# Running-maximum path of phase A: the Pool difference buffer, the per-tile reduce and the accumulator, under the unrolled step loop

A Trainium2 kernel in raw Bass, reviewed for correctness before it was run.

## The reference

~~~python
import numpy as np
import jax
import jax.numpy as jnp
def _softmax(x, axis=-1):
    return jax.nn.softmax(x, axis=axis)
def _gelu(x):
    return jax.nn.gelu(x, approximate=True)
def _silu(x):
    return jax.nn.silu(x)
def _sigmoid(x):
    return jax.nn.sigmoid(x)
def _layernorm(x, axis=-1, eps=1e-5):
    m = jnp.mean(x, axis=axis, keepdims=True)
    v = jnp.var(x, axis=axis, keepdims=True)
    return (x - m) / jnp.sqrt(v + eps)
def _scatter_add(tgt, idx, src, axis=0):
    return tgt.at[idx].add(src)
def _segment_sum(src, seg, n):
    return jax.ops.segment_sum(src, seg, n)
kernel_name = 'mk_conv_seq_d4_conv_nchw16_8d143f'
def setup_inputs(seed: int = 0):
    np.random.seed(seed)
    _w = jnp.asarray
    def _rec_inputs():
        import jax
        import jax.numpy as jnp
        _gk = jax.random.key(seed)
        x = -7.109e-05 + 0.9999 * jax.random.normal(jax.random.fold_in(_gk, 1), (8, 16, 512, 512), jnp.float32)
        return x
    x = _rec_inputs()
    def _L0_conv_setup():
        import jax, jax.numpy as jnp
        import numpy as np
        def _conv2d_same(x, w, b):
            y = jax.lax.conv_general_dilated(x, w, window_strides=(1, 1), padding=((1, 1), (1, 1)), dimension_numbers=('NCHW', 'OIHW', 'NCHW'))
            return y + b[None, :, None, None]
        key = jax.random.key(seed)
        ks = jax.random.split(key, 5)
        B, C, H, W = (16, 16, 512, 512)
        K = 3
        bound = float(np.sqrt(1.0 / (C * K * K)))
        x = jax.random.normal(ks[0], (B, C, H, W), dtype=jnp.float32)
        w1 = jax.random.uniform(ks[1], (C, C, K, K), minval=-bound, maxval=bound, dtype=jnp.float32)
        b1 = jax.random.uniform(ks[2], (C,), minval=-bound, maxval=bound, dtype=jnp.float32)
        w2 = jax.random.uniform(ks[3], (C, C, K, K), minval=-bound, maxval=bound, dtype=jnp.float32)
        b2 = jax.random.uniform(ks[4], (C,), minval=-bound, maxval=bound, dtype=jnp.float32)
        return {'x': x, 'w1': w1, 'b1': b1, 'w2': w2, 'b2': b2}
    _L0_conv_all = _L0_conv_setup()
    _L0_conv_in = {k: v for k, v in _L0_conv_all.items() if k in ('w1', 'b1', 'w2', 'b2', )}
    del _L0_conv_all
    def _L1_conv_setup():
        import jax, jax.numpy as jnp
        import numpy as np
        def _conv2d_same(x, w, b):
            y = jax.lax.conv_general_dilated(x, w, window_strides=(1, 1), padding=((1, 1), (1, 1)), dimension_numbers=('NCHW', 'OIHW', 'NCHW'))
            return y + b[None, :, None, None]
        key = jax.random.key(seed)
        ks = jax.random.split(key, 5)
        B, C, H, W = (16, 16, 512, 512)
        K = 3
        bound = float(np.sqrt(1.0 / (C * K * K)))
        x = jax.random.normal(ks[0], (B, C, H, W), dtype=jnp.float32)
        w1 = jax.random.uniform(ks[1], (C, C, K, K), minval=-bound, maxval=bound, dtype=jnp.float32)
        b1 = jax.random.uniform(ks[2], (C,), minval=-bound, maxval=bound, dtype=jnp.float32)
        w2 = jax.random.uniform(ks[3], (C, C, K, K), minval=-bound, maxval=bound, dtype=jnp.float32)
        b2 = jax.random.uniform(ks[4], (C,), minval=-bound, maxval=bound, dtype=jnp.float32)
        return {'x': x, 'w1': w1, 'b1': b1, 'w2': w2, 'b2': b2}
    _L1_conv_all = _L1_conv_setup()
    _L1_conv_in = {k: v for k, v in _L1_conv_all.items() if k in ('w1', 'b1', 'w2', 'b2', )}
    del _L1_conv_all
    def _L2_conv_setup():
        import jax, jax.numpy as jnp
        import numpy as np
        WL = 8
        LOSS_TH = 10.0
        BIT = 8
        def _round(x):
            return jnp.round(x)
        def part_quant1(x, mx, bitwidth, en=1):
            if en == 1:
                lsb = 2.0 ** (_round(jnp.log2(mx / 2.0 ** (bitwidth - 1))) + 1.0)
            else:
                lsb = 2.0 ** (_round(jnp.log2(mx / 2.0 ** bitwidth)) + 1.0)
            return _round(x / lsb) * lsb
        key = jax.random.key(seed)
        x = jax.random.normal(key, (1, 16, 1024, 1024), dtype=jnp.float32)
        return {'x': x}
    _L2_conv_all = _L2_conv_setup()
    _L2_conv_in = {k: v for k, v in _L2_conv_all.items() if k in ()}
    del _L2_conv_all
    def _L3_conv_setup():
        import jax, jax.numpy as jnp
        import numpy as np
        def _conv2d_same(x, w, b):
            y = jax.lax.conv_general_dilated(x, w, window_strides=(1, 1), padding=((1, 1), (1, 1)), dimension_numbers=('NCHW', 'OIHW', 'NCHW'))
            return y + b[None, :, None, None]
        key = jax.random.key(seed)
        ks = jax.random.split(key, 5)
        B, C, H, W = (16, 16, 512, 512)
        K = 3
        bound = float(np.sqrt(1.0 / (C * K * K)))
        x = jax.random.normal(ks[0], (B, C, H, W), dtype=jnp.float32)
        w1 = jax.random.uniform(ks[1], (C, C, K, K), minval=-bound, maxval=bound, dtype=jnp.float32)
        b1 = jax.random.uniform(ks[2], (C,), minval=-bound, maxval=bound, dtype=jnp.float32)
        w2 = jax.random.uniform(ks[3], (C, C, K, K), minval=-bound, maxval=bound, dtype=jnp.float32)
        b2 = jax.random.uniform(ks[4], (C,), minval=-bound, maxval=bound, dtype=jnp.float32)
        return {'x': x, 'w1': w1, 'b1': b1, 'w2': w2, 'b2': b2}
    _L3_conv_all = _L3_conv_setup()
    _L3_conv_in = {k: v for k, v in _L3_conv_all.items() if k in ('w1', 'b1', 'w2', 'b2', )}
    del _L3_conv_all
    return {
        "x": x,
        "L0_conv_w1": _L0_conv_in["w1"],
        "L0_conv_b1": _L0_conv_in["b1"],
        "L0_conv_w2": _L0_conv_in["w2"],
        "L0_conv_b2": _L0_conv_in["b2"],
        "L1_conv_w1": _L1_conv_in["w1"],
        "L1_conv_b1": _L1_conv_in["b1"],
        "L1_conv_w2": _L1_conv_in["w2"],
        "L1_conv_b2": _L1_conv_in["b2"],
        "L3_conv_w1": _L3_conv_in["w1"],
        "L3_conv_b1": _L3_conv_in["b1"],
        "L3_conv_w2": _L3_conv_in["w2"],
        "L3_conv_b2": _L3_conv_in["b2"],
    }
def reference(x, L0_conv_w1, L0_conv_b1, L0_conv_w2, L0_conv_b2, L1_conv_w1, L1_conv_b1, L1_conv_w2, L1_conv_b2, L3_conv_w1, L3_conv_b1, L3_conv_w2, L3_conv_b2):
    import jax
    import jax.numpy as jnp
    def _L0_conv_ref(x, w1, b1, w2, b2):
        import jax, jax.numpy as jnp
        import numpy as np
        def _conv2d_same(x, w, b):
            y = jax.lax.conv_general_dilated(x, w, window_strides=(1, 1), padding=((1, 1), (1, 1)), dimension_numbers=('NCHW', 'OIHW', 'NCHW'))
            return y + b[None, :, None, None]
        out = _conv2d_same(x, w1, b1)
        out = jax.nn.relu(out)
        out = _conv2d_same(out, w2, b2)
        return out + x
    def _L1_conv_ref(x, w1, b1, w2, b2):
        import jax, jax.numpy as jnp
        import numpy as np
        def _conv2d_same(x, w, b):
            y = jax.lax.conv_general_dilated(x, w, window_strides=(1, 1), padding=((1, 1), (1, 1)), dimension_numbers=('NCHW', 'OIHW', 'NCHW'))
            return y + b[None, :, None, None]
        out = _conv2d_same(x, w1, b1)
        out = jax.nn.relu(out)
        out = _conv2d_same(out, w2, b2)
        return out + x
    def _L2_conv_ref(x):
        import jax, jax.numpy as jnp
        import numpy as np
        WL = 8
        LOSS_TH = 10.0
        BIT = 8
        def _round(x):
            return jnp.round(x)
        def part_quant1(x, mx, bitwidth, en=1):
            if en == 1:
                lsb = 2.0 ** (_round(jnp.log2(mx / 2.0 ** (bitwidth - 1))) + 1.0)
            else:
                lsb = 2.0 ** (_round(jnp.log2(mx / 2.0 ** bitwidth)) + 1.0)
            return _round(x / lsb) * lsb
        B, N, H, W = x.shape
        wl = WL
        Wb, Hb = (W // wl, H // wl)
        x_left = jnp.pad(x[..., :W - 1], ((0, 0), (0, 0), (0, 0), (1, 0)))
        xc = x - x_left
        In_max = jnp.abs(xc).max()
        x1 = part_quant1(xc, In_max, BIT, en=1)
        b = x1.reshape(B, N, H, Wb, wl).transpose(0, 1, 3, 2, 4)
        c = b.reshape(B, N, Wb, Hb, wl, wl).transpose(0, 2, 3, 1, 4, 5)
        d = c.reshape(B, Wb, Hb, N, wl * wl).transpose(0, 1, 2, 4, 3)[0]
        d1 = jnp.swapaxes(d, -1, -2)
        a1 = d1[:, :, 0:1, :]
        a2 = d1[:, :, 1:2, :]
        a3 = jnp.ones_like(a1)
        a_base = jnp.concatenate([a1, a2, a3], axis=2)
        flat = ((a1.max(-1) - a1.min(-1)).squeeze(-1) < 1e-06) & ((a2.max(-1) - a2.min(-1)).squeeze(-1) < 1e-06)
        ATA = jnp.einsum('whik,whjk->whij', a_base, a_base)
        det = jnp.linalg.det(ATA)
        eye3 = jnp.eye(3, dtype=x.dtype)
        ATA = jnp.where((det == 0)[..., None, None], eye3, ATA)
        ATA_inv = jnp.linalg.inv(ATA)
        base = ATA_inv @ a_base
        p = base @ d
        r = jnp.swapaxes(a_base, -1, -2) @ p
        r1 = part_quant1(jnp.swapaxes(r, -1, -2), In_max, BIT, en=1)
        loss_sum = ((d1 - r1) ** 2).sum(-1)
        rr = jnp.where((loss_sum <= LOSS_TH)[..., None], r1, d1)
        rr = jnp.where(flat[:, :, None, None], d1, rr)
        rr = rr.reshape(Wb, Hb, N, wl, wl).transpose(2, 1, 3, 0, 4).reshape(N, H, W)[None]
        return rr + x_left
    def _L3_conv_ref(x, w1, b1, w2, b2):
        import jax, jax.numpy as jnp
        import numpy as np
        def _conv2d_same(x, w, b):
            y = jax.lax.conv_general_dilated(x, w, window_strides=(1, 1), padding=((1, 1), (1, 1)), dimension_numbers=('NCHW', 'OIHW', 'NCHW'))
            return y + b[None, :, None, None]
        out = _conv2d_same(x, w1, b1)
        out = jax.nn.relu(out)
        out = _conv2d_same(out, w2, b2)
        return out + x
    def _gn(v, G=8, eps=1e-5):
        B_, C_, H_, W_ = v.shape
        g = v.reshape(B_, G, C_ // G, H_, W_)
        m = jnp.mean(g, axis=(2, 3, 4), keepdims=True)
        s = jnp.var(g, axis=(2, 3, 4), keepdims=True)
        return ((g - m) / jnp.sqrt(s + eps)).reshape(v.shape)
    def _ln_c(v, eps=1e-6):
        m = jnp.mean(v, axis=1, keepdims=True)
        s = jnp.var(v, axis=1, keepdims=True)
        return (v - m) / jnp.sqrt(s + eps)
    def _ln_t(v, eps=1e-5):
        m = jnp.mean(v, axis=-1, keepdims=True)
        s = jnp.var(v, axis=-1, keepdims=True)
        return (v - m) / jnp.sqrt(s + eps)
    def _to_tokens(v):
        B_, C_, H_, W_ = v.shape
        return v.reshape(B_, C_, H_ * W_).transpose(0, 2, 1)
    def _from_tokens(t, like):
        B_, C_, H_, W_ = like.shape
        return t.transpose(0, 2, 1).reshape(B_, C_, H_, W_)
    x = _L0_conv_ref(x, L0_conv_w1, L0_conv_b1, L0_conv_w2, L0_conv_b2)
    x = _L1_conv_ref(x, L1_conv_w1, L1_conv_b1, L1_conv_w2, L1_conv_b2)
    x = _L2_conv_ref(x)
    x = _L3_conv_ref(x, L3_conv_w1, L3_conv_b1, L3_conv_w2, L3_conv_b2)
    return x
_drawn_inputs = setup_inputs
def setup_inputs(seed=0):
    import zlib
    import numpy as np
    out = dict(_drawn_inputs(seed))
    spreads = {}
    factors = {'L1_conv_b1': 2.671, 'L3_conv_b1': 6.046}
    for name, (base, spread) in spreads.items():
        noise = np.random.default_rng([zlib.crc32(name.encode()), seed]).standard_normal(out[name].shape)
        drawn = base * np.exp(spread * noise) if base else spread * noise
        out[name] = jnp.asarray(drawn.astype(out[name].dtype))
    for name, factor in factors.items():
        out[name] = (out[name] * factor).astype(out[name].dtype)
    return out
~~~

## The kernel before

This version failed with a data race:

~~~text
RaceCondition: Single-core race (core 0)
WRITE(dw) without proper synchronization with prior op READ(dw) which is DVE instruction #146, but this WRITE is only synchronized with DVE instructions through #145.
Prior Instruction I-2256 : DVE TensorReduce wait:S[d_ready]>=R[DVE_tmp_1960] out=[dt.float32@tile_max_set+7:[[8, 96], [1, 1]]] in=[dt.float32@dw_set+512:[[1024, 96], [1, 512]]] op=AluOpType.max axis=AxisListType.X apply_absolute_value=True  update:S[tile_max_ready]++1
Current Instruction I-389 :  PL TensorTensor wait:S[o_ready]>=R[Pool_tmp_386] out=[dt.float32@dw_set+512:[[1024, 96], [1, 512]]] in=[dt.float32@ow_set+514:[[1026, 96], [1, 512]], dt.float32@ow_set+513:[[1026, 96], [1, 512]]] op=AluOpType.subtract  update:S[d_ready]++1
~~~

~~~python
import numpy as np
import concourse.bass as bass
from concourse import mybir
from contextlib import ExitStack
F32 = mybir.dt.float32
F32R = mybir.dt.float32r
I32 = mybir.dt.int32
ALU = mybir.AluOpType
ACT = mybir.ActivationFunctionType
AX = mybir.AxisListType
C, H, W = 16, 512, 512
ROWS = 6
TILES = -(-(H + 1) // ROWS)
PAIR = 2 * C
LEAD = 2
BLK = 8
LOSS_TH = 10.0
FLAT_TH = 1e-6
MAGIC = 1.5 * 2.0**23
QUAD_X = (2, 3, 0, 1)
QUAD_Y = (3, 0, 1, 2)
QUAD_H = (0, 1, 2, 3)
CONVS_A = [(QUAD_X, QUAD_H), (QUAD_H, QUAD_Y), (QUAD_Y, QUAD_H), (QUAD_H, QUAD_H)]
CONVS_B = [(QUAD_Y, QUAD_H), (QUAD_H, QUAD_H)]
N_CONV = len(CONVS_A) + len(CONVS_B)
UA = 8
UB = 4
def steps_a(images):
    return images * TILES + UA
def steps_b(images):
    return images * TILES + UB
def build_phase_a(nc, x, bands_d, bias_d, mask_d, x2, consts, gmax):
    images = x.shape[0]
    n_tiles = images * TILES
    n_steps = steps_a(images)
    hi_w, lo_w, bias_t = consts
    XR, YR = 4, 8
    with ExitStack() as ctx:
        def sb(name, shape, dt=F32):
            return ctx.enter_context(nc.sbuf_tensor(name, shape, dt))
        def sem(name):
            return ctx.enter_context(nc.semaphore(name))
        w_raw = sb("w_raw", [128, N_CONV, 3, 128])
        mask = sb("mask", [128, 4, n_steps])
        mbias = sb("mbias", [128, 4, n_steps])
        zeros = sb("zeros", [128, W + 1])
        xw = sb("xw", [128, XR, W])
        yw = sb("yw", [128, YR, W])
        hw = {k: sb(f"hw{k}", [128, 2, W]) for k in (1, 3)}
        tw = {k: sb(f"tw{k}", [128, 2, W]) for k in (1, 3)}
        hi = [sb(f"hi{k}", [128, 2, W + 2], F32R) for k in range(4)]
        lo = [sb(f"lo{k}", [128, 2, W + 2], F32R) for k in range(4)]
        ow = sb("ow", [128, 2, W + 1])
        dw = sb("dw", [128, 2, W])
        tile_max = sb("tile_max", [128, UA])
        acc = sb("acc", [128, UA])
        ps = [ctx.enter_context(nc.psum_tensor(f"ps{k}", [128, 2, W], F32)) for k in range(4)]
        params_in = sem("params_in")
        zeroed = sem("zeroed")
        w_split = sem("w_split")
        x_in = [sem(f"x_in{r}") for r in range(XR)]
        edge_zeroed = sem("edge_zeroed")
        lead_stored = sem("lead_stored")
        conv_done = [sem(f"conv_done{k}") for k in range(4)]
        hi_ready = [sem(f"hi_ready{k}") for k in range(4)]
        lo_ready = [sem(f"lo_ready{k}") for k in range(4)]
        h_filled = {k: sem(f"h_filled{k}") for k in (1, 3)}
        t_ready = {k: sem(f"t_ready{k}") for k in (1, 3)}
        y_main = sem("y_main")
        y_pair = sem("y_pair")
        o_ready = sem("o_ready")
        o_stored = [sem(f"o_stored{r}") for r in range(2)]
        d_ready = sem("d_ready")
        tile_max_ready = sem("tile_max_ready")
        acc_done = sem("acc_done")
        max_ready = sem("max_ready")
        block = ctx.enter_context(nc.Block())
        N_ZERO = 13
        def steps(eng, step):
            for s in range(UA):
                step(s, s, lambda d, r, s=s: (s + d) // r)
            with eng.Fori(0, n_steps // UA - 1) as i:
                for j in range(UA, 2 * UA):
                    step(UA * i + j, j, lambda d, r, j=j: UA // r * i + (j + d) // r)
        @block.sync
        def _(sp):
            sp.dma_start(w_raw[:, :, :, :], bands_d).then_inc(params_in, 16)
            sp.dma_start(bias_t[:, :], bias_d).then_inc(params_in, 16)
            sp.dma_start(mask[:, :, :], mask_d[:, 0:4, 0:n_steps]).then_inc(params_in, 16)
            sp.wait_ge(zeroed, N_ZERO)
            sp.dma_start(x2[0:LEAD * C, :], zeros[0:LEAD * C, :]).then_inc(lead_stored, 16)
            def rows(b, h, k):
                return x[b, :, bass.ds(h, k), :].rearrange("c h w -> h c w")
            def load(n, slot, b, t, edge=None):
                sp.wait_ge(y_main, n + 1)
                top, low = xw[64:128, slot, :], xw[0:64, slot, :]
                if edge == "first":
                    sp.dma_start(top, zeros[64:128, 0:W]).then_inc(x_in[slot], 16)
                else:
                    sp.dma_start(top, rows(b, ROWS * t - 4, 4)).then_inc(x_in[slot], 16)
                if edge == "last":
                    sp.dma_start(xw[32:64, slot, :], zeros[32:64, 0:W]).then_inc(edge_zeroed, 16)
                    sp.wait_ge(edge_zeroed, 16 * (b + 1))
                    sp.dma_start(xw[0:32, slot, :], rows(b, ROWS * t, 2)).then_inc(x_in[slot], 16)
                else:
                    sp.dma_start(low, rows(b, ROWS * t, 4)).then_inc(x_in[slot], 16)
            with sp.Fori(0, images // 2) as u:
                for v in range(2):
                    b, first = 2 * u + v, TILES * v
                    n0 = 2 * TILES * u + first
                    load(n0, first % XR, b, 0, "first")
                    with sp.Fori(0, (TILES - 2) // XR) as i:
                        for j in range(1, XR + 1):
                            load(n0 + (XR * i + j), (first + j) % XR, b, XR * i + j)
                    last = TILES - 1
                    load(n0 + last, (first + last) % XR, b, last, "last")
            for n in range(n_tiles, n_steps + 1):
                load(n, n % XR, 0, 1)
            sp.wait_ge(lead_stored, 16)
        @block.gpsimd
        def _(pool):
            pool.memset(zeros[:, :], 0.0).then_inc(zeroed, 1)
            pool.memset(acc[:, :], 0.0).then_inc(zeroed, 1)
            pool.memset(ow[:, :, :], 0.0).then_inc(zeroed, 1)
            pool.memset(yw[:, :, :], 0.0).then_inc(zeroed, 1)
            pool.memset(hw[1][:, :, :], 0.0).then_inc(zeroed, 1)
            def step(s, at, _):
                if at >= 7:
                    n = s - 7
                    pool.wait_ge(o_ready, n + 1)
                    if at >= 9:
                        pool.wait_ge(tile_max_ready, n - 1)
                    r = (at - 7) % 2
                    pool.tensor_tensor(dw[0:96, r, :], ow[0:96, r, 1:W + 1], ow[0:96, r, 0:W],
                                       ALU.subtract).then_inc(d_ready, 1)
            steps(pool, step)
            pool.wait_ge(max_ready, 1)
            pool.partition_all_reduce(gmax[:, 1:2], gmax[:, 0:1], 128, bass.bass_isa.ReduceOp.max) \
                .then_inc(max_ready, 1)
            pool.wait_ge(max_ready, 2)
        @block.tensor
        def _(pe):
            pe.wait_ge(w_split, 2)
            def step(s, at, _):
                for k in range(4):
                    if at < 2 * k:
                        continue
                    n, r = s - 2 * k, (at - 2 * k) % 2
                    pe.wait_ge(lo_ready[k], n + 1)
                    if at - 2 * k >= 2:
                        if k in (0, 2):
                            pe.wait_ge(h_filled[k + 1], 2 * n - 3)
                        else:
                            pe.wait_ge(t_ready[k], n - 1)
                    out = ps[k][:, r, :]
                    for kw in range(3):
                        h, l = hi[k][:, r, kw:kw + W], lo[k][:, r, kw:kw + W]
                        pe.matmul(out, hi_w[:, k, kw, :], h, start=kw == 0, stop=False)
                        pe.matmul(out, hi_w[:, k, kw, :], l, start=False, stop=False)
                        last = pe.matmul(out, lo_w[:, k, kw, :], h, start=False, stop=kw == 2)
                    last.then_inc(conv_done[k], 1)
            steps(pe, step)
        @block.scalar
        def _(act):
            act.wait_ge(params_in, 48)
            nc.scalar.activation(hi_w[:, :, :, :], w_raw[:, :, :, :], ACT.Copy).then_inc(w_split, 1)
            def split_x(n, r, slot, rounds):
                act.wait_ge(x_in[slot], 32 * (rounds + 1))
                nc.scalar.activation(hi[0][:, r, 1:W + 1], xw[:, slot, :], ACT.Copy) \
                    .then_inc(hi_ready[0], 1)
            def relu_rows(k, n, at, s_pair):
                r = at % 2
                m, b = mask[:, k - 1, bass.ds(n, 1)], mbias[:, k - 1, bass.ds(n, 1)]
                if at >= 1:
                    act.wait_ge(h_filled[k], 2 * n - 1)
                if at >= 2:
                    act.wait_ge(lo_ready[k], n - 1)
                act.wait_ge(conv_done[k - 1], n + 1)
                nc.scalar.activation(hw[k][:, r, :], ps[k - 1][:, r, :], ACT.Relu, scale=m, bias=b) \
                    .then_inc(h_filled[k], 1)
                if at >= 1:
                    nc.scalar.activation(hw[k][96:128, 1 - r, :], ps[k - 1][0:32, r, :], ACT.Relu,
                                         scale=m[0:32, :], bias=b[0:32, :]).then_inc(h_filled[k], 1)
            def affine_rows(k, n, at):
                r = at % 2
                act.wait_ge(conv_done[k], n + 1)
                if at >= 2:
                    if k == 1:
                        act.wait_ge(y_main, n - 1 + XR)
                    else:
                        act.wait_ge(o_ready, n - 1)
                nc.scalar.activation(tw[k][:, r, :], ps[k][:, r, :], ACT.Identity,
                                     scale=mask[:, k, bass.ds(n, 1)],
                                     bias=mbias[:, k, bass.ds(n, 1)]).then_inc(t_ready[k], 1)
            act.wait_ge(zeroed, N_ZERO)
            split_x(0, 0, 0, 0)
            def step(s, at, quot):
                if at >= 1:
                    act.wait_ge(conv_done[0], s)
                split_x(s + 1, (at + 1) % 2, (at + 1) % XR, quot(1, XR))
                relu_rows(1, s, at, None)
                if at >= 2:
                    affine_rows(1, s - 2, at - 2)
                if at >= 3:
                    n, r = s - 3, (at - 3) % YR
                    act.wait_ge(y_main, n + 2 + XR)
                    nc.scalar.activation(yw[64:96, r, :], yw[96:128, (r + 1) % YR, :], ACT.Copy) \
                        .then_inc(y_pair, 1)
                if at >= 4:
                    relu_rows(3, s - 4, at - 4, None)
                if at >= 6:
                    affine_rows(3, s - 6, at - 6)
                if at >= 7:
                    n = s - 7
                    act.wait_ge(o_ready, n + 1)
                    act.dma_start(x2[bass.ds((ROWS * n + LEAD) * C, ROWS * C), :],
                                  ow[0:96, (at - 7) % 2, :]).then_inc(o_stored[(at - 7) % 2], 16)
            act.wait_ge(w_split, 4)
            steps(act, step)
            stored = n_steps - 7
            act.wait_ge(o_stored[0], 16 * ((stored + 1) // 2))
            act.wait_ge(o_stored[1], 16 * (stored // 2))
        @block.vector
        def _(dve):
            for k in range(4):
                nc.vector.memset(hi[k][:, :, :].bitcast(F32), 0.0).then_inc(zeroed, 1)
                nc.vector.memset(lo[k][:, :, :].bitcast(F32), 0.0).then_inc(zeroed, 1)
            dve.wait_ge(params_in, 48)
            dve.wait_ge(w_split, 1)
            nc.vector.tensor_tensor(lo_w[:, :, :, :], w_raw[:, :, :, :],
                                    hi_w[:, :, :, :].bitcast(F32), ALU.subtract).then_inc(w_split, 1)
            for k in range(4):
                last = nc.vector.tensor_scalar(mbias[:, k, :], mask[:, k, :], bias_t[:, k:k + 1], None,
                                               ALU.mult)
                if k % 2:
                    last.then_inc(w_split, 1)
            dve.wait_ge(zeroed, N_ZERO)
            nc.vector.sem_inc(y_main, XR)
            def low_part(k, n, r, window):
                dve.wait_ge(hi_ready[k], n + 1)
                nc.vector.tensor_tensor(lo[k][:, r, 1:W + 1], window,
                                        hi[k][:, r, 1:W + 1].bitcast(F32), ALU.subtract) \
                    .then_inc(lo_ready[k], 1)
            def split(k, n, at, window, filled, count):
                r = at % 2
                dve.wait_ge(filled, count)
                if at >= 2:
                    dve.wait_ge(conv_done[k], n - 1)
                nc.vector.tensor_copy(hi[k][:, r, 1:W + 1], window).then_inc(hi_ready[k], 1)
                low_part(k, n, r, window)
            low_part(0, 0, 0, xw[:, 0, :])
            def step(s, at, quot):
                low_part(0, s + 1, (at + 1) % 2, xw[:, (at + 1) % XR, :])
                if at >= 1:
                    n = s - 1
                    split(1, n, at - 1, hw[1][:, (at - 1) % 2, :], h_filled[1], 2 * n + 3)
                if at >= 2:
                    n, r = s - 2, at % 2
                    dve.wait_ge(t_ready[1], n + 1)
                    nc.vector.tensor_tensor(yw[:, (at - 2) % YR, :], tw[1][:, r, :],
                                            xw[:, (at - 2) % XR, :], ALU.add).then_inc(y_main, 1)
                if at >= 3:
                    n = s - 3
                    split(2, n, at - 3, yw[:, (at - 3) % YR, :], y_pair, n + 1)
                if at >= 5:
                    n = s - 5
                    split(3, n, at - 5, hw[3][:, (at - 5) % 2, :], h_filled[3], 2 * n + 3)
                if at >= 6:
                    n, r = s - 6, at % 2
                    dve.wait_ge(t_ready[3], n + 1)
                    if at >= 8:
                        dve.wait_ge(o_stored[r], 16 * quot(-6, 2))
                        dve.wait_ge(d_ready, n - 1)
                    nc.vector.tensor_tensor(ow[0:96, r, 1:W + 1], tw[3][0:96, r, :],
                                            yw[0:96, (at - 6) % YR, :], ALU.add).then_inc(o_ready, 1)
                if at >= 8:
                    n = s - 8
                    dve.wait_ge(d_ready, n + 1)
                    nc.vector.tensor_reduce(tile_max[0:96, at % UA:at % UA + 1], dw[0:96, at % 2, :],
                                            AX.X, ALU.max, apply_absolute_value=True) \
                        .then_inc(tile_max_ready, 1)
                if at >= 9:
                    n = s - 9
                    dve.wait_ge(tile_max_ready, n + 1)
                    a = acc[0:96, (at - 9) % UA:(at - 9) % UA + 1]
                    nc.vector.tensor_tensor(a, a, tile_max[0:96, (at - 9) % UA:(at - 9) % UA + 1],
                                            ALU.max).then_inc(acc_done, 1)
            steps(dve, step)
            dve.wait_ge(acc_done, n_steps - 9)
            nc.vector.tensor_reduce(gmax[:, 0:1], acc[:, :], AX.X, ALU.max).then_inc(max_ready, 1)
            dve.wait_ge(max_ready, 2)
def build_phase_q(nc, x2, rr, gmax):
    HB = H // BLK
    HALF = W // 2
    WC = 32
    NB = WC // BLK
    NCH = HALF // WC
    RC = BLK * C
    with ExitStack() as ctx:
        def sb(name, shape, dt=F32):
            return ctx.enter_context(nc.sbuf_tensor(name, shape, dt))
        def sem(name):
            return ctx.enter_context(nc.semaphore(name))
        xc = sb("xc", [128, RC, WC + 1])
        d = sb("d", [128, RC, WC])
        ta = sb("ta", [128, RC, WC])
        tb = sb("tb", [128, RC, WC])
        part = sb("part", [128, BLK, C * NB])
        mom = sb("mom", [128, 3, C, NB])
        edge = sb("edge", [128, 2, BLK, 2 * NB])
        ext = sb("ext", [128, 2, 2, NB])
        coef = sb("coef", [128, 3, C, NB])
        cen = sb("cen", [128, 2, C, NB])
        tmp = sb("tmp", [128, C, NB])
        loss = sb("loss", [128, C, NB])
        keep = sb("keep", [128, C, NB])
        small = sb("small", [128, 16, NB])
        q = sb("q", [128, 8])
        zq = sb("zq", [128, W])
        scales = sem("scales")
        chain = sem("chain")
        chunk_in = sem("chunk_in")
        xc_free = sem("xc_free")
        result = sem("result")
        r_stored = sem("r_stored")
        pads = sem("pads")
        zeroed = sem("zeroed_q")
        sq_in, sq_out = sem("sq_in"), sem("sq_out")
        block = ctx.enter_context(nc.Block())
        @block.gpsimd
        def _(pool):
            pool.memset(zq[:, :], 0.0).then_inc(zeroed, 1)
        @block.sync
        def _(sp):
            sp.wait_ge(zeroed, 1)
            sp.dma_start(rr[0:LEAD * C, :], zq[0:LEAD * C, :]).then_inc(pads, 16)
            tail = (LEAD + H) * C
            sp.dma_start(rr[tail:tail + (TILES * ROWS - H) * C, :], zq[0:(TILES * ROWS - H) * C, :]) \
                .then_inc(pads, 16)
            src = x2[LEAD * C:(LEAD + H) * C, :].rearrange("(hb rc) w -> hb rc w", rc=RC)
            dst = rr[LEAD * C:(LEAD + H) * C, :].rearrange("(hb rc) w -> hb rc w", rc=RC)
            with sp.Fori(0, NCH) as i:
                sp.wait_ge(xc_free, i + 1)
                for half in range(2):
                    sp.dma_start(xc[HB * half:HB * (half + 1), :, :],
                                 src[:, :, bass.ds(WC * i + HALF * half, WC + 1)]).then_inc(chunk_in, 16)
                sp.wait_ge(result, i + 1)
                for half in range(2):
                    sp.dma_start(dst[:, :, bass.ds(WC * i + HALF * half, WC)],
                                 d[HB * half:HB * (half + 1), :, :]).then_inc(r_stored, 16)
            sp.wait_ge(r_stored, 32 * NCH)
            sp.wait_ge(pads, 32)
        @block.scalar
        def _(act):
            with act.Fori(0, NCH) as i:
                act.wait_ge(sq_in, i + 1)
                nc.scalar.activation(tb[:, :, :], tb[:, :, :], ACT.Square).then_inc(sq_out, 1)
        @block.vector
        def _(dve):
            v = nc.vector
            lsb, inv = q[:, 1:2], q[:, 2:3]
            v.tensor_scalar(q[:, 0:1], gmax[:, 1:2], float(2.0**0.5), None, ALU.mult).then_inc(scales, 1)
            dve.wait_ge(scales, 1)
            v.tensor_scalar(q[:, 3:4].bitcast(I32), q[:, 0:1].bitcast(I32), 0x7F800000, None,
                            ALU.bitwise_and).then_inc(scales, 1)
            dve.wait_ge(scales, 2)
            v.tensor_scalar(lsb, q[:, 3:4], 2.0**-6, None, ALU.mult).then_inc(scales, 1)
            dve.wait_ge(scales, 3)
            v.reciprocal(inv, lsb).then_inc(scales, 1)
            dve.wait_ge(scales, 4)
            v.sem_inc(xc_free, 1)
            def by_block(t):
                t = t.rearrange("p c b -> p (c b)")
                return t.rearrange("p (o n k) -> p o n k", o=1, k=1).broadcast_to([128, BLK, C * NB, BLK])
            def cells(t):
                return t.rearrange("p (r c) (b k) -> p r (c b) k", c=C, k=BLK)
            def channel(t, c):
                one = t.rearrange("p (r c) w -> p r c w", c=C)[:, :, c:c + 1, :]
                return one.broadcast_to([128, BLK, C, WC])
            def rows(t):
                return t.rearrange("p (r c) w -> p r c w", c=C)
            def over_c(t):
                return t.broadcast_to([128, C, NB])
            def chunk(i, count):
                def then(ins):
                    count[0] += 1
                    ins.then_inc(chain, 1)
                    dve.wait_ge(chain, count[0])
                def tt(out, a, b, op):
                    then(v.tensor_tensor(out, a, b, op))
                def ts(out, a, s1, s2, op0, op1=None):
                    if op1 is None:
                        then(v.tensor_scalar(out, a, s1, None, op0))
                    else:
                        then(v.tensor_scalar(out, a, s1, s2, op0, op1))
                def quantise(t, scratch):
                    ts(scratch, t, inv, MAGIC, ALU.mult, ALU.add)
                    ts(t, scratch, MAGIC, lsb, ALU.subtract, ALU.mult)
                def block_sum(out, t):
                    then(v.tensor_reduce(part[:, :, :], cells(t), AX.X, ALU.add))
                    then(v.tensor_reduce(out.rearrange("p c b -> p (c b)"),
                                         part[:, :, :].rearrange("p r n -> p n r"), AX.X, ALU.add))
                D, A, B = d[:, :, :], ta[:, :, :], tb[:, :, :]
                dve.wait_ge(chunk_in, 32 * i + 32)
                dve.wait_ge(r_stored, 32 * i)
                tt(D, xc[:, :, 1:WC + 1], xc[:, :, 0:WC], ALU.subtract)
                v.sem_inc(xc_free, 1)
                quantise(D, A)
                for a in range(2):
                    tt(rows(A), rows(D), channel(D, a), ALU.mult)
                    block_sum(mom[:, a, :, :], A)
                block_sum(mom[:, 2, :, :], D)
                for m, op in enumerate((ALU.max, ALU.min)):
                    then(v.tensor_reduce(
                        edge[:, m, :, :],
                        rows(D)[:, :, 0:2, :].rearrange("p r c (b k) -> p r (c b) k", k=BLK), AX.X, op))
                    then(v.tensor_reduce(ext[:, m, :, :].rearrange("p c b -> p (c b)"),
                                         edge[:, m, :, :].rearrange("p r n -> p n r"), AX.X, op))
                def sm(k):
                    return small[:, k:k + 1, :]
                tt(small[:, 0:2, :], ext[:, 0, :, :], ext[:, 1, :, :], ALU.subtract)
                ts(small[:, 0:2, :], small[:, 0:2, :], FLAT_TH, None, ALU.is_lt)
                tt(sm(0), sm(0), sm(1), ALU.mult)
                ts(sm(0), sm(0), -1.0, 1.0, ALU.mult, ALU.add)
                s11, s12, s22 = mom[:, 0, 0:1, :], mom[:, 0, 1:2, :], mom[:, 1, 1:2, :]
                s1, s2 = mom[:, 2, 0:1, :], mom[:, 2, 1:2, :]
                n = float(BLK * BLK)
                tt(sm(1), s11, s22, ALU.mult)
                ts(sm(1), sm(1), n, None, ALU.mult)
                for x_, y_, z_, op in ((s12, s2, s1, ALU.add), (s1, s12, s2, ALU.add),
                                       (s1, s22, s1, ALU.subtract), (s11, s2, s2, ALU.subtract)):
                    tt(sm(2), x_, y_, ALU.mult)
                    tt(sm(2), sm(2), z_, ALU.mult)
                    tt(sm(1), sm(1), sm(2), op)
                tt(sm(2), s12, s12, ALU.mult)
                ts(sm(2), sm(2), n, None, ALU.mult)
                tt(sm(1), sm(1), sm(2), ALU.subtract)
                ts(sm(1), sm(1), 0.0, None, ALU.is_equal)
                for k, (x_, y_, s_) in enumerate(((s1, s1, s11), (s1, s2, s12), (s2, s2, s22))):
                    tt(sm(3 + k), x_, y_, ALU.mult)
                    ts(sm(3 + k), sm(3 + k), -1.0 / n, None, ALU.mult)
                    tt(sm(3 + k), sm(3 + k), s_, ALU.add)
                c11, c12, c22 = sm(3), sm(4), sm(5)
                tt(sm(6), c11, c22, ALU.mult)
                tt(sm(7), c12, c12, ALU.mult)
                tt(sm(6), sm(6), sm(7), ALU.subtract)
                ts(sm(7), sm(6), 0.0, None, ALU.is_equal)
                tt(sm(6), sm(6), sm(7), ALU.add)
                then(v.reciprocal(sm(6), sm(6)))
                g3 = mom[:, 2, :, :]
                for a, s_ in enumerate((s1, s2)):
                    tt(tmp[:, :, :], g3, over_c(s_), ALU.mult)
                    ts(tmp[:, :, :], tmp[:, :, :], -1.0 / n, None, ALU.mult)
                    tt(cen[:, a, :, :], mom[:, a, :, :], tmp[:, :, :], ALU.add)
                for a, own in enumerate((c22, c11)):
                    tt(coef[:, a, :, :], cen[:, a, :, :], over_c(own), ALU.mult)
                    tt(tmp[:, :, :], cen[:, 1 - a, :, :], over_c(c12), ALU.mult)
                    tt(coef[:, a, :, :], coef[:, a, :, :], tmp[:, :, :], ALU.subtract)
                    tt(coef[:, a, :, :], coef[:, a, :, :], over_c(sm(6)), ALU.mult)
                tt(tmp[:, :, :], coef[:, 0, :, :], over_c(s1), ALU.mult)
                tt(coef[:, 2, :, :], g3, tmp[:, :, :], ALU.subtract)
                tt(tmp[:, :, :], coef[:, 1, :, :], over_c(s2), ALU.mult)
                tt(coef[:, 2, :, :], coef[:, 2, :, :], tmp[:, :, :], ALU.subtract)
                ts(coef[:, 2, :, :], coef[:, 2, :, :], 1.0 / n, None, ALU.mult)
                tt(keep[:, :, :], mom[:, 0, :, :], mom[:, 0, :, :], ALU.is_equal)
                tt(keep[:, :, :], keep[:, :, :], over_c(sm(1)), ALU.mult)
                for a in range(3):
                    then(v.copy_predicated(coef[:, a, :, :], keep[:, :, :].bitcast(I32), mom[:, a, :, :]))
                base_times(then, A, D, 0)
                base_times(then, B, D, 1)
                tt(A, A, B, ALU.add)
                tt(cells(A), cells(A), by_block(coef[:, 2, :, :]), ALU.add)
                quantise(A, B)
                tt(B, D, A, ALU.subtract)
                v.sem_inc(sq_in, 1)
                dve.wait_ge(sq_out, i + 1)
                block_sum(loss[:, :, :], B)
                ts(loss[:, :, :], loss[:, :, :], LOSS_TH, None, ALU.is_le)
                tt(keep[:, :, :], loss[:, :, :], over_c(sm(0)), ALU.mult)
                then(v.copy_predicated(cells(D), by_block(keep[:, :, :].bitcast(I32)), cells(A)))
                v.sem_inc(result, 1)
            def base_times(then, out, D, a):
                for r in range(BLK):
                    shape = [128, C, NB, BLK]
                    base = rows(D)[:, r, a:a + 1, :].rearrange("p c (b k) -> p c b k", k=BLK)
                    o = rows(out)[:, r, :, :].rearrange("p c (b k) -> p c b k", k=BLK)
                    p = coef[:, a, :, :].rearrange("p c (b k) -> p c b k", k=1)
                    ins = v.tensor_tensor(o, base.broadcast_to(shape), p.broadcast_to(shape), ALU.mult)
                then(ins)
            with dve.Fori(0, NCH) as i:
                chunk(i, [0])
                dve.sem_clear(chain)
def build_phase_b(nc, x2, rr, mask_d, out, consts):
    images = out.shape[0]
    n_tiles = images * TILES
    n_steps = steps_b(images)
    hi_w, lo_w, bias_t = consts
    XR = 4
    K0 = len(CONVS_A)
    with ExitStack() as ctx:
        def sb(name, shape, dt=F32):
            return ctx.enter_context(nc.sbuf_tensor(name, shape, dt))
        def sem(name):
            return ctx.enter_context(nc.semaphore(name))
        mask = sb("mask_b", [128, n_steps])
        mbias = sb("mbias_b", [128, n_steps])
        left = sb("left", [128, XR, W])
        fit = sb("fit", [128, XR, W])
        xw = sb("xw_b", [128, XR, W])
        hw = sb("hw_b", [128, 2, W])
        hi = [sb(f"hi_b{k}", [128, 2, W + 2], F32R) for k in range(2)]
        lo = [sb(f"lo_b{k}", [128, 2, W + 2], F32R) for k in range(2)]
        ow = sb("ow_b", [128, 2, W])
        ps = [ctx.enter_context(nc.psum_tensor(f"ps_b{k}", [128, 2, W], F32)) for k in range(2)]
        params_in = sem("params_in_b")
        ready = sem("ready_b")
        tile_in = [sem(f"tile_in{r}") for r in range(XR)]
        x_ready = sem("x_ready_b")
        conv_done = [sem(f"conv_done_b{k}") for k in range(2)]
        hi_ready = [sem(f"hi_ready_b{k}") for k in range(2)]
        lo_ready = [sem(f"lo_ready_b{k}") for k in range(2)]
        h_filled = sem("h_filled_b")
        o_ready = sem("o_ready_b")
        o_stored = [sem(f"o_stored_b{r}") for r in range(2)]
        block = ctx.enter_context(nc.Block())
        N_READY = 6
        def steps(eng, step):
            for s in range(UB):
                step(s, s, lambda d, r, s=s: (s + d) // r)
            with eng.Fori(0, n_steps // UB - 1) as i:
                for j in range(UB, 2 * UB):
                    step(UB * i + j, j, lambda d, r, j=j: UB // r * i + (j + d) // r)
        @block.sync
        def _(sp):
            sp.dma_start(mask[:, :], mask_d[:, 4, 0:n_steps]).then_inc(params_in, 16)
            def load(n, slot, g, t):
                sp.wait_ge(x_ready, n + 1)
                for buf, src, row, w in ((left, x2, g, W), (fit, rr, t, W)):
                    sp.dma_start(buf[96:128, slot, :], src[bass.ds(ROWS * C * row, PAIR), 0:w]) \
                        .then_inc(tile_in[slot], 16)
                    sp.dma_start(buf[0:96, slot, :], src[bass.ds(ROWS * C * row + PAIR, ROWS * C), 0:w]) \
                        .then_inc(tile_in[slot], 16)
            with sp.Fori(0, images // 2) as u:
                for v in range(2):
                    first = TILES * v
                    n0 = 2 * TILES * u + first
                    with sp.Fori(0, TILES // XR) as i:
                        for j in range(XR):
                            load(n0 + (XR * i + j), (first + j) % XR, n0 + (XR * i + j), XR * i + j)
                    for t in range(TILES // XR * XR, TILES):
                        load(n0 + t, (first + t) % XR, n0 + t, t)
            for n in range(n_tiles, n_steps + 1):
                load(n, n % XR, 0, 0)
        @block.gpsimd
        def _(pool):
            pool.memset(hw[:, :, :], 0.0).then_inc(ready, 1)
            def store(n, r, rounds, b, t, rows):
                pool.wait_ge(o_ready, n + 1)
                pool.dma_start(out[b, :, bass.ds(ROWS * t, rows), :].rearrange("c h w -> h c w"),
                               ow[0:rows * C, r, :]).then_inc(o_stored[r], 16)
            with pool.Fori(0, images) as b:
                with pool.Fori(0, TILES // 2 - 1) as i:
                    for r in range(2):
                        store(TILES * b + (2 * i + r), r, None, b, 2 * i + r, ROWS)
                for r in range(2):
                    t = TILES - 2 + r
                    store(TILES * b + t, r, None, b, t, min(ROWS, H - ROWS * t))
            for r in range(2):
                pool.wait_ge(o_stored[r], 16 * (n_tiles // 2))
        @block.tensor
        def _(pe):
            pe.wait_ge(ready, N_READY)
            def step(s, at, _):
                for k in range(2):
                    if at < 2 * k:
                        continue
                    n, r = s - 2 * k, at % 2
                    pe.wait_ge(lo_ready[k], n + 1)
                    if at - 2 * k >= 2:
                        if k == 0:
                            pe.wait_ge(h_filled, 2 * n - 3)
                        else:
                            pe.wait_ge(o_ready, n - 1)
                    o = ps[k][:, r, :]
                    for kw in range(3):
                        h, l = hi[k][:, r, kw:kw + W], lo[k][:, r, kw:kw + W]
                        pe.matmul(o, hi_w[:, K0 + k, kw, :], h, start=kw == 0, stop=False)
                        pe.matmul(o, hi_w[:, K0 + k, kw, :], l, start=False, stop=False)
                        last = pe.matmul(o, lo_w[:, K0 + k, kw, :], h, start=False, stop=kw == 2)
                    last.then_inc(conv_done[k], 1)
            steps(pe, step)
        @block.scalar
        def _(act):
            act.wait_ge(ready, N_READY)
            def split_x(n, r, slot):
                act.wait_ge(x_ready, n + 1 + XR)
                nc.scalar.activation(hi[0][:, r, 1:W + 1], xw[:, slot, :], ACT.Copy) \
                    .then_inc(hi_ready[0], 1)
            split_x(0, 0, 0)
            def step(s, at, quot):
                if at >= 1:
                    act.wait_ge(conv_done[0], s)
                split_x(s + 1, (at + 1) % 2, (at + 1) % XR)
                r = at % 2
                m, b = mask[:, bass.ds(s, 1)], mbias[:, bass.ds(s, 1)]
                if at >= 1:
                    act.wait_ge(h_filled, 2 * s - 1)
                if at >= 2:
                    act.wait_ge(lo_ready[1], s - 1)
                act.wait_ge(conv_done[0], s + 1)
                nc.scalar.activation(hw[:, r, :], ps[0][:, r, :], ACT.Relu, scale=m, bias=b) \
                    .then_inc(h_filled, 1)
                if at >= 1:
                    nc.scalar.activation(hw[96:128, 1 - r, :], ps[0][0:32, r, :], ACT.Relu,
                                         scale=m[0:32, :], bias=b[0:32, :]).then_inc(h_filled, 1)
            steps(act, step)
        @block.vector
        def _(dve):
            for k in range(2):
                nc.vector.memset(hi[k][:, :, :].bitcast(F32), 0.0).then_inc(ready, 1)
                nc.vector.memset(lo[k][:, :, :].bitcast(F32), 0.0).then_inc(ready, 1)
            dve.wait_ge(params_in, 16)
            nc.vector.tensor_scalar(mbias[:, :], mask[:, :], bias_t[:, K0:K0 + 1], None, ALU.mult) \
                .then_inc(ready, 1)
            dve.wait_ge(ready, N_READY)
            nc.vector.sem_inc(x_ready, XR)
            def layer_input(n, slot, rounds):
                dve.wait_ge(tile_in[slot], 64 * (rounds + 1))
                nc.vector.tensor_tensor(xw[:, slot, :], fit[:, slot, :], left[:, slot, :], ALU.add) \
                    .then_inc(x_ready, 1)
            def low_part(k, n, r, window):
                dve.wait_ge(hi_ready[k], n + 1)
                nc.vector.tensor_tensor(lo[k][:, r, 1:W + 1], window,
                                        hi[k][:, r, 1:W + 1].bitcast(F32), ALU.subtract) \
                    .then_inc(lo_ready[k], 1)
            layer_input(0, 0, 0)
            low_part(0, 0, 0, xw[:, 0, :])
            def step(s, at, quot):
                layer_input(s + 1, (at + 1) % XR, quot(1, XR))
                if at >= 1:
                    n, r = s - 1, (at - 1) % 2
                    dve.wait_ge(h_filled, 2 * n + 3)
                    if at >= 3:
                        dve.wait_ge(conv_done[1], n - 1)
                    nc.vector.tensor_copy(hi[1][:, r, 1:W + 1], hw[:, r, :]).then_inc(hi_ready[1], 1)
                    low_part(1, n, r, hw[:, r, :])
                low_part(0, s + 1, (at + 1) % 2, xw[:, (at + 1) % XR, :])
                if at >= 2:
                    n, r = s - 2, at % 2
                    dve.wait_ge(conv_done[1], n + 1)
                    if at >= 4:
                        dve.wait_ge(o_stored[r], 16 * quot(-2, 2))
                    nc.vector.scalar_tensor_tensor(ow[0:96, r, :], ps[1][0:96, r, :],
                                                   bias_t[0:96, K0 + 1:K0 + 2],
                                                   xw[0:96, (at - 2) % XR, :], ALU.add, ALU.add) \
                        .then_inc(o_ready, 1)
            steps(dve, step)
def build(nc, x, bands_d, bias_d, mask_d, out):
    images = x.shape[0]
    x2 = nc.dram_tensor("layer1_rows", [(LEAD + ROWS * (steps_a(images) - 7)) * C, W + 1], F32).ap()
    rr = nc.dram_tensor("layer2_rows", [(LEAD + ROWS * TILES) * C, W], F32).ap()
    with ExitStack() as ctx:
        hi_w = ctx.enter_context(nc.sbuf_tensor("hi_w", [128, N_CONV, 3, 128], F32R))
        lo_w = ctx.enter_context(nc.sbuf_tensor("lo_w", [128, N_CONV, 3, 128], F32R))
        bias_t = ctx.enter_context(nc.sbuf_tensor("bias_t", [128, N_CONV], F32))
        gmax = ctx.enter_context(nc.sbuf_tensor("gmax", [128, 2], F32))
        consts = (hi_w, lo_w, bias_t)
        build_phase_a(nc, x, bands_d, bias_d, mask_d, x2, consts, gmax)
        build_phase_q(nc, x2, rr, gmax)
        build_phase_b(nc, x2, rr, mask_d, out, consts)
def lay_out_bands(ws):
    bands = np.zeros((128, N_CONV, 3, 128), ws[0].dtype)
    for k, (w, (src, dst)) in enumerate(zip(ws, CONVS_A + CONVS_B)):
        for out_row in range(ROWS):
            for kh in range(3):
                row = out_row + kh
                p = PAIR * src[row // 2] + C * (row % 2)
                m = PAIR * dst[out_row // 2] + C * (out_row % 2)
                bands[p:p + C, k, :, m:m + C] = w[:, :, kh, :].transpose(1, 2, 0)
    return bands
def lay_out_bias(bs):
    t = np.zeros((128, N_CONV), bs[0].dtype)
    for k, (b, (_, dst)) in enumerate(zip(bs, CONVS_A + CONVS_B)):
        for out_row in range(ROWS):
            m = PAIR * dst[out_row // 2] + C * (out_row % 2)
            t[m:m + C, k] = b
    return t
def row_masks(images):
    t = np.zeros((128, 5, steps_a(images)), np.float32)
    starts = [-3, -2, -1, 0, -1]
    for k, (_, dst) in enumerate(CONVS_A + CONVS_B[:1]):
        for out_row in range(ROWS):
            m = PAIR * dst[out_row // 2] + C * (out_row % 2)
            n = np.arange(images * TILES)
            h = ROWS * (n % TILES) + starts[k] + out_row
            t[m:m + C, k, :len(n)] = ((h >= 0) & (h < H)).astype(np.float32)
    return t
def kernel(x, L0_conv_w1, L0_conv_b1, L0_conv_w2, L0_conv_b2, L1_conv_w1, L1_conv_b1, L1_conv_w2,
           L1_conv_b2, L3_conv_w1, L3_conv_b1, L3_conv_w2, L3_conv_b2):
    import concourse.bacc as bacc
    from concourse.bass_utils import run_bass_kernel_spmd
    x = np.ascontiguousarray(x)
    ws = [np.asarray(w) for w in (L0_conv_w1, L0_conv_w2, L1_conv_w1, L1_conv_w2, L3_conv_w1, L3_conv_w2)]
    bs = [np.asarray(b) for b in (L0_conv_b1, L0_conv_b2, L1_conv_b1, L1_conv_b2, L3_conv_b1, L3_conv_b2)]
    arrays = {"x_in": x, "bands_in": lay_out_bands(ws), "bias_in": lay_out_bias(bs),
              "mask_in": row_masks(x.shape[0])}
    nc = bacc.Bacc("TRN2", target_bir_lowering=False, num_devices=1)
    args = [nc.dram_tensor(name, a.shape, mybir.dt.from_np(a.dtype), kind="ExternalInput").ap()
            for name, a in arrays.items()]
    out = nc.dram_tensor("out", x.shape, F32, kind="ExternalOutput").ap()
    build(nc, *args, out)
    r = run_bass_kernel_spmd(nc, [arrays], core_ids=[0])
    return r.results[0]["out"]
~~~

## The change

Phase A streams 688 row tiles through four convolutions. As each tile is finished it takes the horizontal difference on Pool, reduces its absolute maximum on the Vector engine, and folds that into an eight-column accumulator for the global maximum that phase Q needs. The change makes Pool wait for the reduce of the tile two back on every step of the unrolled loop. It folds each tile's maximum into `acc` in the same step as its reduce, so each of the 688 tiles is counted once before the final `gmax` reduction.

~~~diff
--- before.py
+++ after.py
@@ -127,9 +127,9 @@
             def step(s, at, _):
                 if at >= 7:
                     n = s - 7
                     pool.wait_ge(o_ready, n + 1)
-                    if at >= 9:
+                    if at >= 8:
                         pool.wait_ge(tile_max_ready, n - 1)
                     r = (at - 7) % 2
                     pool.tensor_tensor(dw[0:96, r, :], ow[0:96, r, 1:W + 1], ow[0:96, r, 0:W],
                                        ALU.subtract).then_inc(d_ready, 1)
@@ -278,16 +278,14 @@
                     dve.wait_ge(d_ready, n + 1)
                     nc.vector.tensor_reduce(tile_max[0:96, at % UA:at % UA + 1], dw[0:96, at % 2, :],
                                             AX.X, ALU.max, apply_absolute_value=True) \
                         .then_inc(tile_max_ready, 1)
-                if at >= 9:
-                    n = s - 9
                     dve.wait_ge(tile_max_ready, n + 1)
-                    a = acc[0:96, (at - 9) % UA:(at - 9) % UA + 1]
-                    nc.vector.tensor_tensor(a, a, tile_max[0:96, (at - 9) % UA:(at - 9) % UA + 1],
+                    a = acc[0:96, at % UA:at % UA + 1]
+                    nc.vector.tensor_tensor(a, a, tile_max[0:96, at % UA:at % UA + 1],
                                             ALU.max).then_inc(acc_done, 1)
             steps(dve, step)
-            dve.wait_ge(acc_done, n_steps - 9)
+            dve.wait_ge(acc_done, n_steps - 8)
             nc.vector.tensor_reduce(gmax[:, 0:1], acc[:, :], AX.X, ALU.max).then_inc(max_ready, 1)
             dve.wait_ge(max_ready, 2)
 def build_phase_q(nc, x2, rr, gmax):
     HB = H // BLK
~~~

## The check

The check is the build for the chip, then a run in the instruction-level simulator with its race detector on. The run must end, and the outputs must be finite and agree with the reference within bounds. The ways it can end:

A. it passes
B. a data race: two accesses to the same memory (SBUF, PSUM or DRAM) that nothing orders, a PSUM bank conflict among them
C. a semaphore race: a wait that different increments can meet, or an increment or clear that is not ordered with a wait and can change what the wait sees
D. deadlock or hang: instructions wait on each other for ever, whether the build finds the cycle, the simulator stops, or the run times out
E. NaN or inf turns up in an output or on the way
F. wrong values: finite, but they differ from the reference by more than the check allows
G. a read of memory that was never written or still holds another tile's data, or an access out of bounds
H. the build refuses the kernel: no space, an operand or instruction that the hardware rules do not allow, or a check of the builder such as low-precision accumulation
I. the chip stops the program with an error

## The review, before the run

**Loop shape.** `TILES` is 86 and `n_steps` is 8·86+8 = 696. `steps` emits a prelude with `at` = 0..7, then 86 trips with `at` = 8..15. A guard `at >= 9` is therefore false at `j = 8` of every trip, not only once. That explains the reported race: `Pool` at n = 9 overwrote `dw` row 1 without waiting for the reduce of n = 7.

**dw (Pool writes, Vector reads).** With `if at >= 8`, Pool runs `pool.wait_ge(tile_max_ready, n - 1)` for every n ≥ 1. That count means reduce n-2, the last reader of the same half, has finished. At n = 1 the value is 0 and passes at once. The read side has `dve.wait_ge(d_ready, n + 1)`. Safe.

**tile_max and acc.** The reduce is followed by `dve.wait_ge(tile_max_ready, n + 1)`, so the fold never reads a stale column. Completion on an engine is counted in order, so that wait also covers the fold of n-8 on the same `acc` column. The rewrite of a `tile_max` column eight steps later is covered by the previous step's wait. `acc` is zeroed over all 128 partitions and `N_ZERO` = 5 + 8 = 13.

**Counts.** Folds run for s = 8..695, which is 688 increments and equals `n_steps - 8`. The old version would have skipped one fold per trip. The junk tile n = 688 is differenced by Pool but never reduced. Tile 687 carries two padding rows of raw x; their differences are far below the true maximum and cannot change the power-of-two step.

**Other guards.** The largest remaining thresholds are 8 in phase A (among them `at - 2 * k >= 2` with k = 3, and `o_stored` at `at >= 8`) and 4 in phase B with `UB` = 4. None exceeds the first unrolled index.

**Deadlock.** Vector step s needs Pool tile s-8. That needs `o_ready` from Vector step s-2 and reduce s-10, also from step s-2. There is no cycle. At the tail, loads run to n = 696 and need `y_main` ≥ 697; it reaches 698. Stores number 345 even and 344 odd, matching the final waits.

**PSUM.** Each `ps[k][:, r, :]` is one 2 KiB bank, and reuse waits on `h_filled` ≥ 2n-3 or `t_ready` ≥ n-1. Safe.

**Image edges.** The last tile zeroes `xw[32:64]` and waits on `edge_zeroed` before the final load. The masks, together with the zeros loaded into `xw` at the image edges, keep rows 512–515 of images 0–6 zero, so phase B's halo reads get zeros.

**Phase Q.** Dependent Vector instructions are separated by waits on `chain`, which is cleared only after its last wait. `r_stored`, `chunk_in`, `xc_free` and `sq_out` match trip by trip. The 3×3 determinant, the centred solve and the round-to-even constant agree with the reference. Loads end at column 513 = W+1.

**Phase B.** `tile_in` rises 64 per tile, the `x_ready` offset is `XR`, and the store counts are 344 per half. All match. `rr` and `x2` accesses stay in bounds.

**Least trusted place.** In phase B, `layer_input(s + 1, ...)` writes the `xw` slot that the preceding `scalar_tensor_tensor` (tile s-3) has just read, because (s+1) and (s-3) agree modulo 4. Only Vector program order separates them; the last proven completion is `layer_input(s)`. This is a write after a read on one in-order engine. The Trainium skill's page "VectorE: DVE Perf Modes" documents stale data for the opposite order, read after write, and says the next operation starts after the pipeline empties. A detector that also demanded a semaphore here would flag it.

**Numerics.** The hi/lo split keeps convolution error near fp32. Rounding in `quantise` may flip a few dozen elements by one step (about 0.125) against the reference, a small fraction of the output.

**Build.** The earlier version already built and reached the simulator, and the edit adds no new operand form.

Chances: A 75%, B 11%, C 2%, D 3%, E 1%, F 5%, G 1%, H 1%, I 1%.

Forecast: A

## The result

The version failed with a data race.

~~~text
RaceCondition: Single-core race (core 0)
WRITE(xw_b) without proper synchronization with prior op READ(xw_b) which is DVE instruction #8467, but this WRITE is only synchronized with DVE instructions through #8464.
Prior Instruction I-3427 : DVE TensorScalarPtr wait:S[conv_done_b1]>=1 out=[dt.float32@ow_b_set:[[1024, 96], [1, 512]]] in=[dt.float32@ps_b1_set:[[1024, 96], [1, 512]], dt.float32@bias_t_set+5:[[6, 96], [1, 1]], dt.float32@xw_b_set:[[2048, 96], [1, 512]]] op0=AluOpType.add reverse0=False op1=AluOpType.add reverse1=False apply_transpose=False is_tensor_scalar_addr=False is_scalar_tensor_tensor=True is_tensor_tensor_scan=False negate_second_output=False  update:S[o_ready_b]++1
Current Instruction I-3429 : DVE TensorTensor wait:S[tile_in0]>=128 out=[dt.float32@xw_b_set:[[2048, 128], [1, 512]]] in=[dt.float32@fit_set:[[2048, 128], [1, 512]], dt.float32@left_set:[[2048, 128], [1, 512]]] op=AluOpType.add  update:S[x_ready_b]++1
~~~

## The repair

A later version passed the same check. Against the failing version:

~~~diff
--- before.py
+++ after.py
@@ -634,6 +634,8 @@
             layer_input(0, 0, 0)
             low_part(0, 0, 0, xw[:, 0, :])
             def step(s, at, quot):
+                if at >= 3:
+                    dve.wait_ge(o_ready, s - 2)
                 layer_input(s + 1, (at + 1) % XR, quot(1, XR))
                 if at >= 1:
                     n, r = s - 1, (at - 1) % 2
~~~

## Why

The fault is in phase B's `vector` block, which the change did not touch. `layer_input(s + 1, (at + 1) % XR, quot(1, XR))` opens each step and writes one of the four slots of `xw`. The step closes with `scalar_tensor_tensor`, which reads `xw[0:96, (at - 2) % XR, :]` as the residual. With `XR = 4`, the slot written in step s is the one that step s-1 has just read, since s+1 and s-3 agree modulo 4. The read and the write are therefore neighbouring arithmetic instructions on the Vector engine. Before the repair, no wait ahead of that write told the engine that the read had finished.

The message fits the first slot reuse.
- **The read:** it waits for `conv_done_b1` ≥ 1, which is `dve.wait_ge(conv_done[1], n + 1)` with n = 0. That is step 2, reading tile 0 from slot 0; the printed address has no offset.
- **The write:** it waits for `tile_in0` ≥ 128. `64 * (rounds + 1)` gives 128 when rounds = 1, and `quot(1, XR)` is (3+1)//4 = 1 at step 3. That is `layer_input` of tile 4 into slot 0.

The instruction numbers fit as well, if each arithmetic instruction counts one. The end of step 2 is then:
- #8464, the `tensor_copy` into `hi[1]`
- #8465, the low part of layer 1
- #8466, the low part of layer 0
- #8467, the `scalar_tensor_tensor`

The last completion the engine has been told of is the `tensor_copy`, through `dve.wait_ge(hi_ready[k], n + 1)` in `low_part(1, ...)`. That gives "through #8464". The write's own wait on `tile_in` rests on loads released by older `x_ready` counts, which say nothing about the read. `o_ready`, the semaphore the read does raise, was awaited only by the tensor engine and by Pool.

The repair inserts `dve.wait_ge(o_ready, s - 2)` under `if at >= 3` before `layer_input`. The `scalar_tensor_tensor` of tile s-3 carries `.then_inc(o_ready, 1)` and brings the count to s-2, so the wait passes only once that read is complete. At step 3 the threshold is 1, which is tile 0. Smaller steps write slots not used before, and the unrolled loop runs with `at` = 4..7, so the guard holds on every later trip. The awaited instruction comes earlier in the same stream and needs nothing from the new `layer_input`, so no cycle arises. This is a real order between read and write, not a way of hiding them from the detector, and the version with it passed.

The edited lines of the change (`if at >= 8`, the fold into `acc`, `n_steps - 8`) have nothing to do with this failure. The earlier report on `dw` did not come back, and those lines stand in the version that passed. The faulty lines of phase B were already in the version before. That the earlier race stopped that run before phase B is an inference from the phases being built one after the other.

The evidence does not settle whether the data would ever have been wrong without the wait, nor what the wait costs in time (not run).

## On a chip

Nothing shown settles whether a chip would be harmed. The Trainium skill's page "VectorE: DVE Perf Modes" measures stale data without a semaphore for a read after a write on that engine, not for this write after a read. It also says that a next operation that is not held starts before the earlier one's pipeline has emptied; by that page's model this `layer_input` is not held, because all its operands and those of the read before it start in the first quadrant.

## The review in hindsight

The review named the exact pair of instructions and the modulo-4 reuse, then gave B 11% and forecast A. It saw the cause and chose another letter.

The sentence "Only Vector program order separates them" was right. The step that went wrong came after it: a detector that asks for a semaphore was treated as a mere possibility: "A detector that also demanded a semaphore here would flag it." That program order would satisfy the detector was not checked.

The earlier message already stated the detector's measure: a write is "only synchronized with DVE instructions through #145", a count of proven completions. That example crossed engines, so it did not decide the same-engine case alone. The kernel's own habit pointed the same way. Phase Q waits on `chain` after its dependent Vector operations, and phase A's Vector code waits before it rewrites `hi[1]` to `hi[3]` and `ow`; the `xw` slot in phase B stood out as lacking such a wait.

The review also leaned on half of the page's statement, that the next operation starts after the pipeline empties. The same page adds that an operation not held starts earlier.

A small slip: the last proven completion was not `layer_input(s)` but the `tensor_copy` after it, through `hi_ready[1]`. The conclusion does not depend on it.

The count of the changed lines in phase A was right, and the version that passed keeps them.

## What to carry to other kernels

For every ring buffer, check the rewrite against its last reader even when both run on the same engine, and look for a wait or an explicit drain that proves this reader complete; the race detector here did not accept program order on the Vector engine. When a first race is cured, check the phases that follow as well, because the report names one race and code outside the change can hold the next. A place in a review where a rewrite on the Vector engine rests only on program order should carry the weight of the forecast, not a footnote.
